# A change to a kernel

A Trainium2 kernel in raw Bass. Each change is traced through the code before it is run; then its result is given, and at the end why.

## The inputs

From the reference program:

~~~python
kernel_name = 'mk_decoder_postln_d1_seqx_r8_706f54'
~~~

The reference program's inputs, by name, type and shape:

~~~text
x: float32 [4, 512, 128]
ctx_1024: float32 [4, 77, 128]
L0_attn_W_in: float32 [642, 128]
L0_attn_conv_w: float32 [384, 1, 4]
L0_attn_conv_b: float32 [384]
L0_attn_A_log: float32 [2]
L0_attn_dt_bias: float32 [2]
L0_attn_D_skip: float32 [2]
L0_attn_W_out: float32 [128, 256]
L0_xattn_Wq: float32 [128, 128]
L0_xattn_bq: float32 [128]
L0_xattn_Wk: float32 [128, 128]
L0_xattn_bk: float32 [128]
L0_xattn_Wv: float32 [128, 128]
L0_xattn_bv: float32 [128]
L0_xattn_Wo: float32 [128, 128]
L0_xattn_bo: float32 [128]
L0_ffn_router_w: float32 [8, 128]
L0_ffn_w1: float32 [8, 256, 128]
L0_ffn_v1: float32 [8, 256, 128]
L0_ffn_w2: float32 [8, 256, 128]
~~~

## The kernel

This version passes the check below. Parts that the changes do not touch are left out, as marked.

~~~python
from contextlib import ExitStack
import numpy as np
import concourse.bass as bass
from concourse import mybir
F32 = mybir.dt.float32
F32R = mybir.dt.float32r
U32 = mybir.dt.uint32
ALU = mybir.AluOpType
ACT = mybir.ActivationFunctionType
AX = mybir.AxisListType
P = 128
NB, L, D = 4, 512, 128
NT = L // P
NS = 64
NC = 3
TAPS = 4
NH = 2
HA, DH, G, J = 16, 8, 4, 4
S = 77
E, FC = 8, 2
U = E * FC
# ... lines 22 to 24 left out
SCALE = float(DH) ** -0.5
CW, CB, ALOG, DTB, DSK, BQ, BK = 0, 12, 15, 17, 19, 21, 25
NSMALL = 29
IDENT, TRI, LAST, ONES, MQ, MK, KEEP, IND, SELC, IOTA = 0, 128, 256, 384, 512, 513, 514, 515, 531, 539
NCST = 547
WZ, WX, WDT = 0, 256, 640
# ... lines 31 to 48 left out
def decoder_kernel(nc, x_feat, x_tok, ctx_feat, small, cst, bo_row, w_in, w_out, wq, wk, wv, wo,
                   router, w1, v1, w2, bv_row, out):
    with ExitStack() as ctx:
# ... lines 52 to 55 left out
        xf = sb("xf", [P, NB * L])
        xfH = sb("xfH", [P, NB * L], F32R)
        xfL = sb("xfL", [P, NB * L], F32R)
# ... lines 59 to 62 left out
        winH = sb("winH", [P, 640], F32R)
        winL = sb("winL", [P, 640], F32R)
# ... lines 65 to 74 left out
        tri = con[:, TRI:TRI + P]
        last = con[:, LAST:LAST + P]
        ones = con[:, ONES:ONES + P]
        cwh = sb("cwh", [P, NC * TAPS + NC])
        sel = sb("sel", [P, HA + E], F32R)
        aexp = sb("aexp", [P, NH])
        dtx = sb("dtx", [P, 5, NB * NT * NH])
        dta = sb("dta", [P, NB * NT * NH])
        sc = sb("sc", [P, NB, 4, NT * NH])
# ... lines 84 to 86 left out
        kst = sb("kst", [P, HA, S], F32R)
        vst = sb("vst", [P, HA, 32])
        scb = sb("scb", [P, 4, NT * NH])
        xt = sb("xt", [P, NT, D])
        raw = sb("raw", [P, NC, TAPS - 1 + L])
        acc = sb("acc", [P, NC, L])
        tap = sb("tap", [P, NC, L])
        xs = sb("xs", [P, NC, L])
# ... lines 95 to 98 left out
        res = [sb(f"res{k}", [P, NT, D]) for k in range(3)]
# ... lines 100 to 105 left out
        qst = sb("qst", [P, G, L], F32R)
# ... lines 107 to 109 left out
        mt = sb("mt", [P, L], F32R)
        pr = sb("pr", [P, 2, J, L])
# ... lines 112 to 130 left out
        y1 = acc
        ecs = pr[0:NS, 0, 0:NH, :]
        clow = pr[0:NS, 0, NH, :]
        x2c = rsum
        q32 = dd
        x1bo = res[0]
        def xtok(h, c):
            return raw[:, h, TAPS - 1 + c * P:TAPS - 1 + (c + 1) * P]
# ... lines 139 to 146 stand in the diff
        c_low, stored = sem("c_low"), sem("stored")
        su = {n: sem(f"su_{n}") for n in (
            "high", "low", "taps", "dt_p", "dt_x", "dt_neg", "dt_exp", "log1p", "dt", "dta", "aexp",
            "cs_p", "cs", "end_p", "end_d", "end_exp", "total", "key_p", "key32", "keyH",
# ... lines 151 to 157 stand in the diff
            res0=1, res1=1, stat0=4, stat1=4, stat2=4, mv0=4, mv1=4, mv2=4,
            norm0=4, norm1=4, norm2=4, x1l=1, qh_r=4, qst_r=4, tmax=16, msplit=3,
            att_r=1, rs_r=1, x2l=1, lgv=13, topv=8, moe_u=U, moe_h=U,
            scb_r=1, tap_add=3, copies=8, mask_r=2, csd_r=2, yg_r=2, bo_r=1, eps0=1, eps1=1, eps2=1, rstd0=1, rstd1=1, rstd2=1,
            yadd=E,
        )
        done = {n: sem(n) for n in counts}
        def reach(eng, name, b, k, alone=False):
            if k <= 0:
                return
            v = counts[name] * b + k
            if not isinstance(v, int):
                if alone:
                    v = eng.to_reg(v)
                    eng.wait_ge(ld_c, 32)
                eng.wait_ge(done[name], v)
            elif v > 0:
                eng.wait_ge(done[name], v)
        def row(b):
            return bass.ds(b * L, L)
        block = ctx.enter_context(nc.Block())
        LAST_TAP = (2, 0, 1)
        AT_CONV, AT_SCAN, AT_GATE, AT_NORM, AT_QUERY, AT_MAX, AT_SCORE = (
# ... lines 181 to 184 left out
        def _(sp):
# ... lines 186 to 194 left out
            sp.dma_start(wout[:, :, :], w_out).then_inc(ld_late, 16)
            sp.dma_start(bo[:, :], bo_row).then_inc(ld_late, 16)
            sp.dma_start(bv[:, :], bv_row).then_inc(ld_late, 16)
            sp.dma_start(wos[:, :], wo).then_inc(ld_late, 16)
            sp.dma_start(wr[:, :], router).then_inc(ld_late, 16)
            sp.dma_start(w1s[:, 0, :], w1).then_inc(ld_moe, 16)
            sp.dma_start(w1s[:, 1, :], v1).then_inc(ld_moe, 16)
            sp.dma_start(w2s[:, :, :], w2).then_inc(ld_moe, 16)
            def load_tokens(b):
                reach(sp, "res0", b - 1, 1)
                sp.dma_start(xt[:, :, :], x_tok[:, b, :, :]).then_inc(ld_tok, 16)
            def lower_c(b):
# ... lines 207 to 212 stand in the diff
                sp.dma_start(out[:, b, :, :], res[2][:, :, :]).then_inc(stored, 16)
            load_tokens(0)
            lower_c(0)
            with sp.Fori(1, NB) as b:
# ... lines 217 to 219 left out
                total = sp.to_reg(16 * b)
                sp.wait_ge(ld_c, 32)
                sp.wait_ge(stored, total)
            store(NB - 1)
            sp.wait_ge(stored, 16 * NB)
        @block.tensor
        def _(pe):
            def split3(o, wH, wL, xH, xL, signal):
                pe.matmul(o, wH, xH, start=True, stop=False)
                pe.matmul(o, wH, xL, start=False, stop=False)
                pe.matmul(o, wL, xH, start=False, stop=True).then_inc(signal, 1)
# ... lines 231 to 237 stand in the diff
                pe.wait_ge(ld_c, 32)
                pe.wait_ge(su["dta"], 2)
                pe.matmul(M[1][:, 0:NB * NT * NH], tri, dta[:, :], start=True, stop=True).then_inc(su["cs_p"], 1)
                pe.wait_ge(su["cs"], 1)
                pe.matmul(M[2][:, 0:NB * NT * NH].rearrange("p (b c) -> p b c", b=NB), last,
                          sc[:, :, 0, :], start=True, stop=True).then_inc(su["end_p"], 1)
            def keys():
                pe.wait_ge(su["high"], 6)
                pe.wait_ge(su["low"], 6)
                pe.wait_ge(su["end_d"], 1)
                pe.wait_ge(su["total"], 1)
                for g in range(G):
                    split3(KB[g][:, 0:NB * S], wkH[:, g * P:(g + 1) * P], wkL[:, g * P:(g + 1) * P],
                           cxH, cxL, su["key_p"])
            def values_in():
                pe.wait_ge(su["key32"], G)
                for b in range(NB):
                    mm = pe.matmul(M[0][0:S, b * D:(b + 1) * D], cx[:, b * S:(b + 1) * S], wvs[:, :],
                                   start=True, stop=True)
                mm.then_inc(su["val_p"], 1)
            def unit(m, u):
                e, f = divmod(u, FC)
                for which in range(2):
                    k = 2 * u + which
                    if k >= 3:
                        reach(pe, "moe_u" if (k - 3) % 2 == 0 else "moe_h", m, (k - 3) // 2 + 1)
                    w = slice(u * P, (u + 1) * P)
                    if k == 0:
                        reach(pe, "x2h", m, 1)
                    pe.matmul(M[k % 3][:, :], w1H[:, which, w], x2H[:, :], start=True, stop=False)
                    pe.matmul(M[k % 3][:, :], w1L[:, which, w], x2H[:, :], start=False, stop=False)
                    if k == 0:
                        reach(pe, "x2l", m, 1)
                    pe.matmul(M[k % 3][:, :], w1H[:, which, w], x2L[:, :], start=False, stop=True).then_inc(done["ab"], 1)
                if u >= 2:
                    down(m, u - 2)
            def down(m, u):
# ... lines 275 to 279 left out
                for t in range(NT):
                    mm = pe.matmul(Y[:, t * D:(t + 1) * D], mt_h[:, u % 3, t * P:(t + 1) * P], w2s[:, u, :],
                                   start=(u % FC == 0 and t == 0), stop=(u % FC == FC - 1 and t == NT - 1))
                mm.then_inc(done["w2d"], 1)
            def logits(b):
                reach(pe, "x2c_r", b, 1)
                for t in range(NT):
                    mm = pe.matmul(Y[:, t * E:(t + 1) * E], x2c[:, t * P:(t + 1) * P], wr[:, :],
                                   start=True, stop=True)
                mm.then_inc(done["logit"], 1)
            def experts_end(m):
                down(m, U - 2)
                down(m, U - 1)
            def units(m, which):
                if m is not None:
                    for u in which:
                        unit(m, u)
            def columns(m):
                reach(pe, "norm1", m, 4)
                for t in range(NT):
                    mm = pe.transpose(F[0][:, t * P:(t + 1) * P], res[1][:, t, :], ident)
                mm.then_inc(done["x2T"], 1)
            def attention_out(b):
                reach(pe, "att_r", b, 1)
                for t in range(NT):
# ... lines 305 to 332 stand in the diff
                                       start=True, stop=True)
                    mm.then_inc(done["csb"], 1)
                reach(pe, "tap0", b, NC)
                reach(pe, "gz_r", b, NH)
                if m is not None:
                    columns(m)
                    unit(m, 0)
                    logits(m)
# ... lines 341 to 347 stand in the diff
                reach(pe, "dd_r", b, 4, alone=True)
                for c in range(NT - 1):
                    mm = pe.transpose(F[1][:, c * NS:(c + 1) * NS], xs[0:NS, 2, c * P:(c + 1) * P], ident[0:NS, 0:NS])
                mm.then_inc(done["btT"], 1)
                pe.wait_ge(c_low, 16 * (b + 1))
                reach(pe, "dd_r", b, 8)
                for c in range(NT):
                    mm = pe.matmul(F[2][:, c * P:(c + 1) * P], xs[0:NS, 2, c * P:(c + 1) * P],
                                   clow[:, c * P:(c + 1) * P], start=True, stop=True)
                mm.then_inc(done["gdot"], 1)
# ... lines 358 to 362 left out
                for h in range(NH):
                    for c in range(NT - 1):
                        mm = pe.matmul(F[(1, 3)[h]][0:NS, c * P:(c + 1) * P], bw[:, h, c, :],
                                       xtok(h, c), start=True, stop=True)
                    mm.then_inc(done["upd"], 1)
                for h in range(NH):
                    reach(pe, "m_r", b, h + 1)
                    reach(pe, "csd_r", b, h + 1)
                    for c in range(NT):
                        o = F[(0, 2)[h]][:, c * P:(c + 1) * P]
                        mm = pe.matmul(o, xtok(h, c), dd[:, h, c * P:(c + 1) * P],
                                       start=True, stop=(c == 0))
                        if c:
                            reach(pe, "s_r", b, NH * c if c < NT - 1 else 6)
                            mm = pe.matmul(o, st[:, h, c - 1, :], ecs[:, h, c * P:(c + 1) * P],
# ... lines 378 to 383 left out
                for t in range(NT):
                    for h in range(NH):
                        mm = pe.matmul(F[1][:, t * D:(t + 1) * D], y1[:, h, t * P:(t + 1) * P],
# ... lines 387 to 392 left out
                for t in range(NT):
                    mm = pe.transpose(F[3][:, t * P:(t + 1) * P], x1[:, t, :], ident)
# ... lines 395 to 402 left out
                for i in range(NT * G):
# ... lines 404 to 410 left out
                    pe.matmul(F[g][:, 0:J * S], qst[:, g, t * P:(t + 1) * P],
                              kst[:, J * g:J * g + J, :].rearrange("p j s -> p (j s)"),
                              start=True, stop=True).then_inc(done["tsc"], 1)
                reach(pe, "msplit", b, 3)
                for t in range(NT):
                    mm = pe.transpose(F[0][0:2 * HA, t * P:(t + 1) * P],
# ... lines 417 to 447 stand in the diff
            front(0, None)
            pe.wait_ge(su["high"], 7)
# ... lines 450 to 452 left out
            pe.wait_ge(su["moeL"], 1)
            pe.wait_ge(su["moeLv"], 1)
# ... lines 455 to 460 stand in the diff
            logits(NB - 1)
            for u in range(1, U):
                unit(NB - 1, u)
            experts_end(NB - 1)
        @block.scalar
        def _(act):
            def setup():
                act.wait_ge(ld_w, 16)
                act.activation(winH[:, WZ:WX], win[:, WZ:WX], ACT.Copy, scale=0.5).then_inc(su["high"], 1)
                act.activation(winH[:, WX:WDT], win[:, WX:WDT], ACT.Copy).then_inc(su["high"], 1)
                act.wait_ge(ld_x0, 16)
                act.activation(xfH[:, 0:L], xf[:, 0:L], ACT.Copy).then_inc(su["high"], 1)
                act.wait_ge(su["taps"], 1)
            def high_parts():
                act.wait_ge(ld_c, 32)
                act.activation(aexp[:, :], sm[:, ALOG:ALOG + NH], ACT.Exp).then_inc(su["aexp"], 1)
                act.wait_ge(ld_ctx, 64)
                act.activation(cxH, cx, ACT.Copy).then_inc(su["high"], 1)
                act.activation(wkH, wqk[:, 1, :], ACT.Copy).then_inc(su["high"], 1)
                act.activation(wqH[:, :], wqk[:, 0, :], ACT.Copy).then_inc(su["high"], 1)
                act.wait_ge(su["dt_neg"], 1)
                act.activation(dtx[:, 1, :], dtx[:, 1, :], ACT.Exp).then_inc(su["dt_exp"], 1)
                act.wait_ge(ld_x, 16)
                act.activation(xfH[:, L:], xf[:, L:], ACT.Copy).then_inc(su["high"], 1)
                act.wait_ge(su["dt_p"], 1)
            def sums():
                act.wait_ge(su["end_d"], 1)
                act.activation(sc[:, :, 2, :], sc[:, :, 2, :], ACT.Exp).then_inc(su["end_exp"], 1)
                act.wait_ge(su["end_p"], 1)
                act.activation(sc[:, :, 3, :], M[2][:, 0:NB * NT * NH].rearrange("p (b c) -> p b c", b=NB),
                               ACT.Exp).then_inc(su["total"], 1)
                act.wait_ge(su["low"], 6)
            def keys():
                for g in range(G):
                    act.wait_ge(su["key_p"], g + 1)
                    if g:
                        act.wait_ge(su["keyS"], g)
                    act.activation(k32, KB[g][:, 0:NB * S], ACT.Identity,
                                   bias=sm[:, BK + g:BK + g + 1]).then_inc(su["key32"], 1)
            def setup_experts():
                act.wait_ge(ld_moe, 48)
                act.activation(w1H[:, 0, :], w1s[:, 0, :], ACT.Copy, scale=0.5).then_inc(su["moeH"], 1)
                act.activation(w1H[:, 1, :], w1s[:, 1, :], ACT.Copy).then_inc(su["moeH"], 1)
                act.activation(w1s[:, 0, :], w1s[:, 0, :], ACT.Copy, scale=0.5).then_inc(su["moeH"], 1)
            def expert_out(m, e):
                reach(act, "w2d", m, FC * e + FC)
                reach(act, "yadd", m, e - 1)
                if e == 0:
                    reach(act, "lgv", m, 13)
                for t in range(NT):
                    i = act.mul(ye[:, e % 2, t * D:(t + 1) * D], Y[:, t * D:(t + 1) * D], lg[:, 5, t, e:e + 1])
                i.then_inc(done["ye_r"], 1)
            def unit(m, u):
                if u >= 4 and u % 2 == 0:
                    expert_out(m, u // 2 - 2)
                reach(act, "ab", m, 2 * u + 1)
                reach(act, "moe_h", m, u - 1)
                act.activation(mt_u[:, u % 2, :], M[2 * u % 3][:, :], ACT.Tanh).then_inc(done["tanh_m"], 1)
            def units(m, which):
                if m is not None:
                    for u in which:
                        unit(m, u)
            def experts_end(m):
                expert_out(m, E - 2)
                expert_out(m, E - 1)
            def columns(m):
                reach(act, "x2T", m, 1)
                act.activation(x2H[:, :], F[0][:, :], ACT.Copy).then_inc(done["x2h"], 1)
                act.copy(x2c[:, :], F[0][:, :]).then_inc(done["x2c_r"], 1)
# ... lines 530 to 535 stand in the diff
                    for h in range(NH):
                        reach(act, "csb", b, h + 1)
                        reach(act, "csd_r", b - 1, 2)
                        act.activation(ecs[:, h, :], F[1 + h][0:NS, :], ACT.Exp).then_inc(done["ecs_r"], 1)
                        for c in range(NT):
                            act.activation(dd[:, h, c * P:(c + 1) * P], F[1 + h][:, c * P:(c + 1) * P], ACT.Relu,
                                           bias=scb[:, 0, NH * c + h:NH * c + h + 1], scale=-1.0).then_inc(done["dd_r"], 1)
                    for h in range(NH):
                        reach(act, "dd_r", b, NT * (h + 1))
                        act.activation(dd[:, h, :], dd[:, h, :], ACT.Exp, scale=-1.0).then_inc(done["dec"], 1)
                def gate():
                    for h in range(NH):
                        reach(act, "proj", b, 4 + h)
                        reach(act, "gz_r", b - 1, 2)
                        act.activation(gz[:, h, :], ZB[h][:, :], ACT.Tanh).then_inc(done["tanh_z"], 1)
                def silu_x():
# ... lines 552 to 582 stand in the diff
                    for c in range(NT):
                        i = act.mul(xtok(h, c), F[(3, 0)[h]][:, c * P:(c + 1) * P],
                                    scb[:, 1, NH * c + h:NH * c + h + 1])
                    i.then_inc(done["xtok_r"], 1)
                reach(act, "btT", b, 1)
                for h in range(NH):
                    for c in range(NT - 1):
                        act.mul(bw[:, h, c, :], F[1][:, c * NS:(c + 1) * NS],
# ... lines 591 to 598 left out
                act.activation(x1H[:, :], F[3][:, :], ACT.Copy).then_inc(done["x1h"], 1)
                for g in range(G):
                    reach(act, "qdot", b, g + 1)
                    reach(act, "qst_r", b, g - 1)
                    act.activation(q32[:, g % 2, :], F[g][:, :], ACT.Identity,
                                   bias=sm[:, BQ + g:BQ + g + 1]).then_inc(done["q32_r"], 1)
                    act.activation(qst[:, g, :], F[g][:, :], ACT.Identity,
                                   bias=sm[:, BQ + g:BQ + g + 1]).then_inc(done["qh_r"], 1)
                units(m, AT_QUERY)
# ... lines 608 to 627 stand in the diff
                unit(NB - 1, u)
            experts_end(NB - 1)
        @block.vector
        def _(dve):
# ... lines 632 to 652 left out
            def setup():
                dve.wait_ge(su["high"], 2)
                dve.scalar_tensor_tensor(winL[:, WZ:WX], win[:, WZ:WX], 0.5, f32(winH[:, WZ:WX]),
                                         ALU.mult, ALU.subtract).then_inc(su["low"], 1)
                dve.tensor_tensor(winL[:, WX:WDT], win[:, WX:WDT], f32(winH[:, WX:WDT]), ALU.subtract).then_inc(su["low"], 1)
                dve.wait_ge(su["high"], 3)
                dve.tensor_tensor(xfL[:, 0:L], xf[:, 0:L], f32(xfH[:, 0:L]), ALU.subtract).then_inc(su["low"], 1)
                dve.wait_ge(ld_c, 32)
                dve.tensor_scalar(cwh[:, :], sm[:, CW:CW + NC * TAPS + NC], 0.5, None, ALU.mult).then_inc(su["taps"], 1)
                dve.wait_ge(su["zero"], 1)
# ... lines 663 to 669 stand in the diff
            def step_sizes():
                log1p()
                dve.scalar_tensor_tensor(sc[:, :, 1, :], dtx[:, 0, :].rearrange("p (b c) -> p b c", b=NB), 0.0,
                                         dtx[:, 1, :].rearrange("p (b c) -> p b c", b=NB),
                                         ALU.max, ALU.add).then_inc(su["dt"], 1)
                dve.wait_ge(su["dt"], 1)
                dve.wait_ge(su["aexp"], 1)
                for b in range(NB):
                    i = dve.scalar_tensor_tensor(
                        dta[:, b * NT * NH:(b + 1) * NT * NH].rearrange("p (t h) -> p t h", h=NH),
                        sc[:, b, 1, :].rearrange("p (t h) -> p t h", h=NH), -1.0, over(aexp[:, :], NT),
                        ALU.mult, ALU.mult)
                i.then_inc(su["dta"], 1)
                dve.wait_ge(su["dta"], 1)
                dve.tensor_scalar(dta[:, :], dta[:, :], UNDERFLOW, None, ALU.max).then_inc(su["dta"], 1)
                dve.wait_ge(su["high"], 6)
                dve.tensor_tensor(cxL, cx, f32(cxH), ALU.subtract).then_inc(su["low"], 1)
                dve.tensor_tensor(wkL, wqk[:, 1, :], f32(wkH), ALU.subtract).then_inc(su["low"], 1)
                dve.tensor_tensor(wqL[:, :], wqk[:, 0, :], f32(wqH[:, :]), ALU.subtract).then_inc(su["low"], 1)
                dve.wait_ge(su["high"], 7)
                dve.tensor_tensor(xfL[:, L:], xf[:, L:], f32(xfH[:, L:]), ALU.subtract).then_inc(su["low"], 1)
            def sums():
                dve.wait_ge(su["cs_p"], 1)
                dve.tensor_copy(sc[:, :, 0, :], M[1][:, 0:NB * NT * NH].rearrange("p (b c) -> p b c", b=NB)).then_inc(su["cs"], 1)
                dve.wait_ge(su["cs"], 1)
                dve.wait_ge(su["end_p"], 1)
                dve.tensor_tensor(sc[:, :, 2, :], M[2][:, 0:NB * NT * NH].rearrange("p (b c) -> p b c", b=NB),
                                  sc[:, :, 0, :], ALU.subtract).then_inc(su["end_d"], 1)
            def keys():
                for g in range(G):
                    dve.wait_ge(su["key32"], g + 1)
                    if g:
# ... lines 702 to 704 left out
                    dve.scalar_tensor_tensor(kst0, f32(kH), con[:, MK:MK + 1], k32,
                                             ALU.mult, ALU.add).then_inc(su["keyS"], 1)
                    dve.wait_ge(su["keyS"], g + 1)
                    dve.tensor_scalar(kc[:, :, g, :], kst0.rearrange("p (b s) -> p b s", b=NB),
                                      con[:, KEEP:KEEP + 1], None, ALU.mult).then_inc(su["key_in"], 1)
# ... lines 710 to 714 left out
            def unit(m, u):
                a, k = M[2 * u % 3], M[(2 * u + 1) % 3]
                reach(dve, "tanh_m", m, u + 1)
                dve.scalar_tensor_tensor(mt_u[:, u % 2, :], mt_u[:, u % 2, :], 1.0, a[:, :],
                                         ALU.add, ALU.mult).then_inc(done["moe_u"], 1)
                reach(dve, "moe_u", m, u + 1)
                reach(dve, "ab", m, 2 * u + 2)
                reach(dve, "w2d", m, u - 2)
                dve.tensor_tensor(mt_h[:, u % 3, :], mt_u[:, u % 2, :], k[:, :], ALU.mult).then_inc(done["moe_h"], 1)
            def units(m, which):
                if m is not None:
                    for u in which:
                        unit(m, u)
# ... lines 728 to 737 left out
            def normalise(k, b, out):
                reach(dve, f"mv{k}", b, NT)
                reach(dve, f"rstd{k}", b, 1)
                for t in range(NT):
                    dve.tensor_scalar(out[:, t, :], res[k][:, t, :], mv[:, k, t, 0:1], rstd[:, k, 1, t:t + 1],
                                      ALU.subtract, ALU.mult).then_inc(done[f"norm{k}"], 1)
            def front(b, m):
                def tap_one(i, k):
                    dve.scalar_tensor_tensor(acc[:, i, :], raw[:, i, k:k + L], cwh[:, TAPS * i + k:TAPS * i + k + 1],
                                             acc[:, i, :], ALU.mult, ALU.add).then_inc(done["conv"], 1)
                def gate():
                    for h in range(NH):
# ... lines 750 to 784 stand in the diff
                units(m, AT_CONV[2:])
                reach(dve, "gdot", b, 1)
                for h in range(NH):
                    reach(dve, "mask_r", b, h + 1)
                    dve.tensor_tensor(dd[:, h, :], dd[:, h, :], F[2][:, :], ALU.mult).then_inc(done["m_r"], 1)
                units(m, AT_SCAN)
# ... lines 791 to 840 left out
                units(m, AT_MAX[1:])
                units(m, AT_SCORE)
                if m is None:
                    dve.wait_ge(su["moeH"], 3)
# ... lines 845 to 856 stand in the diff
                dve.tensor_tensor(res[1][:, :, :], F[0][:, :].rearrange("p (t d) -> p t d", t=NT),
                                  x1bo[:, :, :], ALU.add).then_inc(done["res1"], 1)
                statistics(1, b)
            def low_columns(b):
                reach(dve, "x2h", b, 1)
                reach(dve, "x2c_r", b, 1)
                dve.tensor_tensor(x2L[:, :], F[0][:, :], f32(x2H[:, :]), ALU.subtract).then_inc(done["x2l"], 1)
# ... lines 864 to 871 left out
            def router(b):
# ... lines 873 to 890 left out
                iota = con[:, IOTA:IOTA + E]
# ... lines 892 to 894 left out
                then(dve.tensor_tensor(lg[:, 3, :, :], lg[:, 3, :, :], lg[:, 4, :, :], ALU.add))
                then(dve.tensor_tensor(lg[:, 4, :, :], lg[:, 2, :, :], lg[:, 3, :, :], ALU.mult))
                then(dve.tensor_tensor(lg[:, 5, :, :], lg[:, 4, :, :], per_expert(lmx[:, 3, :]), ALU.mult))
            setup()
# ... lines 899 to 904 stand in the diff
            router_logits(NB - 1)
            router(NB - 1)
            for u in range(U):
                unit(NB - 1, u)
            statistics(2, NB - 1)
            normalise(2, NB - 1, res[2])
        @block.gpsimd
        def _(pool):
            def setup():
                pool.memset(half[:, :], -0.5).then_inc(su["half"], 1)
                pool.memset(raw[:, :, 0:TAPS - 1], 0.0).then_inc(su["zero"], 1)
                pool.memset(kst[:, :, :].bitcast(F32), 0.0).then_inc(su["zero"], 1)
# ... lines 917 to 922 left out
                pool.tensor_copy(sel[:, :], con[:, IND:IND + HA + E]).then_inc(su["sel"], 1)
# ... lines 924 to 926 left out
            def tap_adds(b):
                for i in range(NC):
                    reach(pool, "tap_r", b, i + 1)
                    pool.tensor_tensor(acc[:, i, 1:], acc[:, i, 1:], tap[:, i, 0:L - 1], ALU.add).then_inc(done["tap_add"], 1)
            def static_copies(b):
                if isinstance(b, int):
                    pool.wait_ge(su["key_in"], G)
                    pool.wait_ge(su["val_in"], 1)
# ... lines 935 to 940 stand in the diff
                    rows = slice(32 * j, 32 * j + 32)
                    pool.tensor_copy(kst[rows, j:HA:J, :], kc[rows, b, :, :]).then_inc(done["copies"], 1)
                reach(pool, "copies", b, J)
                for g in range(G):
                    pool.tensor_copy(vst[0:S, J * g:J * g + J, DH * g:DH * g + DH],
                                     vc[:, b, 32 * g:32 * g + 32].rearrange("p (j d) -> p j d", j=J)).then_inc(done["copies"], 1)
# ... lines 947 to 955 left out
            def unit(m, u):
                if u >= 4 and u % 2 == 0:
                    expert_add(m, u // 2 - 2)
            def experts_end(m):
                expert_add(m, E - 2)
                expert_add(m, E - 1)
                deviation(2, m)
            def units(m, which):
                if m is not None:
                    for u in which:
                        unit(m, u)
            def deviation(k, b):
                reach(pool, f"mv{k}", b, NT, alone=True)
                pool.tensor_scalar(rstd[:, k, 0, :], mv[:, k, :, 1], EPS, None, ALU.add).then_inc(done[f"eps{k}"], 1)
# ... lines 970 to 976 stand in the diff
                    pool.wait_ge(su["total"], 1)
                    pool.wait_ge(ld_late, 80)
                pool.tensor_copy(scb[:, :, :], sc[:, b, :, :]).then_inc(done["scb_r"], 1)
# ... lines 980 to 986 stand in the diff
                    reach(pool, "dec", b, h + 1)
                    dd_h = dd[:, h, :].rearrange("p (c q) -> p c q", c=NT)
                    pool.tensor_tensor(dd_h, dd_h, tri.unsqueeze(1).broadcast_to([P, NT, P]), ALU.mult).then_inc(done["mask_r"], 1)
                pool.wait_ge(c_low, 16 * (b + 1))
                for h in range(NH):
                    reach(pool, "ecs_r", b, h + 1)
                    pool.tensor_tensor(ecs[:, h, :], clow[:, :], ecs[:, h, :], ALU.mult).then_inc(done["csd_r"], 1)
                units(m, AT_SCAN)
# ... lines 995 to 1061 left out
~~~

## The check

Each version is built for the chip and then run in the instruction-level simulator with its race detector on. The run must end, and the outputs must be finite and agree with the reference within bounds. A version can fail by a data race, a semaphore race, a deadlock, NaN or inf, wrong values, a read of memory that it has not written, or a refusal by the build. The simulator fills memory that was never written with NaN and refuses most reads of bytes that still belong to an earlier tile. The race detector takes semaphore waits and drains, with what follows from them, as order. Queue order serves between TensorE's matmuls and transposes, except in the row-tile case below; on another engine it does not order a compute instruction's write after an earlier compute instruction's read, whatever the distance. It also counts as data races, when nothing orders them, two engines on one PSUM bank and 32-partition quadrant, reads included; two matmuls from different row tiles of one tiling mode into one bank and quadrant; and two Pool instructions in which different Q7 cores both read or both write the same 16 partitions, the cores being counted from each operand's start partition. A wait on an engine's compute instruction covers its earlier compute instructions. Most reads of SBUF or PSUM bytes last written under another tensor's name are refused, padding included.

## Change 1, to the kernel above

~~~diff
--- before.py
+++ after.py
@@ -139,8 +139,8 @@
         F = [ctx.enter_context(nc.psum_tensor(f"front{i}", [P, 512], F32)) for i in range(4)]
         M = [ctx.enter_context(nc.psum_tensor(f"moe{i}", [P, 512], F32)) for i in range(3)]
         Y = ctx.enter_context(nc.psum_tensor("moe_y", [P, 512], F32))
-        XB = (F[1], M[1], M[2])
-        ZB = (F[3], M[0])
+        XB = (M[0], M[1], M[2])
+        ZB = (M[0], M[1])
         KB = (M[0], M[1], M[2], Y)
         ld_x0, ld_x, ld_tok, ld_late, ld_ctx, ld_w, ld_c, ld_moe = (sem(n) for n in (
             "ld_x0", "ld_x", "ld_tok", "ld_late", "ld_ctx", "ld_w", "ld_c", "ld_moe"))
@@ -151,7 +151,7 @@
             "keyS", "key_in", "val_p", "val_in", "zero", "sel", "moeH", "moeL", "moeLv", "half")}
         counts = dict(
             proj=5, csb=2, xtT=2, btT=1, gdot=1, upd=2, ydot=2, wout_d=1, x1T=1, qdot=4, tsc=16,
-            mT=1, ksc=HA, pv=4, wo_d=1, x2T=1, logit=1, ab=2 * U, w2d=U,
+            mT=1, ksc=HA, pv=4, psum=1, wo_d=1, x2T=1, logit=1, ab=2 * U, w2d=U,
             raw_c=3, tap0=3, tap_r=3, tanh_c=3, tanh_z=2, ecs_r=2, dd_r=8, dec=2, xtok_r=2, x1h=1, q32_r=4, mt_r=1,
             prob=HA, x2h=1, x2c_r=1, lexp=1, tanh_m=U, ye_r=E,
             conv=6, xs_r=3, gz_r=2, bw_r=6, m_r=2, s_r=6, y1_r=2,
@@ -207,6 +207,7 @@
                 reach(sp, "csd_r", b - 1, 2)
                 reach(sp, "gdot", b - 1, 1)
                 reach(sp, "xs_r", b, 1)
+                reach(sp, "pv", b - 1, 3)
                 sp.dma_start(clow[:, :], xs[NS:P, 2, :]).then_inc(c_low, 16)
             def store(b):
                 reach(sp, "norm2", b, 4)
@@ -231,7 +232,7 @@
             def steps():
                 pe.wait_ge(ld_x, 16)
                 for t in range(NB * NT):
-                    mm = pe.matmul(M[0][:, NH * t:NH * t + NH], xf[:, t * P:(t + 1) * P],
+                    mm = pe.matmul(F[0][:, NH * t:NH * t + NH], xf[:, t * P:(t + 1) * P],
                                    win[:, WDT:WDT + NH], start=True, stop=True)
                 mm.then_inc(su["dt_p"], 1)
             def sums():
@@ -305,28 +306,61 @@
                     mm = pe.matmul(F[0][:, t * D:(t + 1) * D], att[:, t * P:(t + 1) * P], wos[:, :],
                                    start=True, stop=True)
                 mm.then_inc(done["wo_d"], 1)
+            def project(bank, b, col):
+                split3(bank[:, :], winH[:, col:col + P], winL[:, col:col + P],
+                       xfH[:, row(b)], xfL[:, row(b)], done["proj"])
+            def project_x(b):
+                for i in range(NC):
+                    project(XB[i], b, WX + i * P)
+            def project_z(b):
+                for h in range(NH):
+                    reach(pe, "tap0", b, h + 1)
+                    project(ZB[h], b, WZ + h * P)
+            def scores(b, h):
+                i = h % 2
+                reach(pe, "prob", b, h - 1)
+                pe.matmul(F[i][0:S, :], kst[:, h, :], qst[:, h // J, :], start=True, stop=False)
+                pe.matmul(F[i][0:S, :], sel[:, h:h + 1].to_broadcast([P, S]), mt[:, :],
+                          start=False, stop=True).then_inc(done["ksc"], 1)
+            def values(b, g):
+                reach(pe, "prob", b, J * g + J)
+                if g == 0:
+                    reach(pe, "copies", b, 8)
+                for j in range(J):
+                    mm = pe.matmul(F[3][32 * j:32 * j + 32, :], ones[:, 32 * g:32 * g + 32], pr[:, g % 2, j, :],
+                                   start=(g == 0), stop=(g == G - 1))
+                if g == G - 1:
+                    mm.then_inc(done["psum"], 1)
+                for j in range(J):
+                    mm = pe.matmul(F[2][32 * j:32 * j + 32, :], vst[:, J * g + j, :], pr[:, g % 2, j, :],
+                                   start=(g == 0), stop=(g == G - 1))
+                mm.then_inc(done["pv"], 1)
+            def second_half(m, b):
+                if b is not None:
+                    project_x(b)
+                for h in range(HA // 2, HA):
+                    scores(m, h)
+                    g, j = divmod(h, J)
+                    if j == J - 1:
+                        values(m, g - 1)
+                    if h == HA - 3 and b is not None:
+                        project_z(b)
+                values(m, G - 1)
             def front(b, m):
-                def project(bank, col):
-                    split3(bank[:, :], winH[:, col:col + P], winL[:, col:col + P],
-                           xfH[:, row(b)], xfL[:, row(b)], done["proj"])
-                def project_z():
-                    for h in range(NH):
-                        project(ZB[h], WZ + h * P)
-                for i in range(NC):
-                    project(XB[i], WX + i * P)
-                if m is not None:
-                    attention_out(m)
-                    project_z()
-                if m is None:
+                if m is not None:
+                    second_half(m, b)
+                else:
+                    project_x(b)
                     steps()
                     pe.wait_ge(su["zero"], 5)
                     pe.wait_ge(su["sel"], 1)
                     pe.wait_ge(su["dt_x"], 1)
-                    project_z()
+                    project_z(b)
                     sums()
                 reach(pe, "scb_r", b, 1)
                 for h in range(NH):
-                    reach(pe, "tap0", b, 1 + h)
+                    if h == 1 and m is not None:
+                        attention_out(m)
                     for c in range(NT):
                         col = scb[:, 0, NH * c + h:NH * c + h + 1]
                         mm = pe.matmul(F[1 + h][:, c * P:(c + 1) * P], col.to_broadcast([P, P]), ident,
@@ -341,7 +375,6 @@
                 units(m, AT_CONV[1:])
                 for h in range(NH):
                     reach(pe, "xs_r", b, h + 2)
-                    reach(pe, "gz_r", b, h + 1)
                     for c in range(NT):
                         mm = pe.transpose(F[(3, 0)[h]][:, c * P:(c + 1) * P], xs[:, h, c * P:(c + 1) * P], ident)
                     mm.then_inc(done["xtT"], 1)
@@ -417,31 +450,14 @@
                                       smHL[:, t, :, :].rearrange("p k h -> p (k h)"), ident)
                 mm.then_inc(done["mT"], 1)
                 reach(pe, "mt_r", b, 1)
-                def scores(h):
-                    i = h % 2
-                    reach(pe, "prob", b, h - 1)
-                    pe.matmul(F[i][0:S, :], kst[:, h, :], qst[:, h // J, :], start=True, stop=False)
-                    pe.matmul(F[i][0:S, :], sel[:, h:h + 1].to_broadcast([P, S]), mt[:, :],
-                              start=False, stop=True).then_inc(done["ksc"], 1)
-                def values(g):
-                    reach(pe, "prob", b, J * g + J)
-                    if g == 0:
-                        reach(pe, "copies", b, 8)
-                    for o, w in ((F[2], lambda h: vst[:, h, :]), (F[3], lambda h: ones[:, 32 * g:32 * g + 32])):
-                        for j in range(J):
-                            mm = pe.matmul(o[32 * j:32 * j + 32, :], w(J * g + j), pr[:, g % 2, j, :],
-                                           start=(g == 0), stop=(g == G - 1))
-                    mm.then_inc(done["pv"], 1)
-                for h in range(HA):
-                    scores(h)
+                for h in range(HA // 2):
+                    scores(b, h)
                     g, j = divmod(h, J)
                     if j == 1:
                         units(m, at_score(g))
-                        if g == 2 and m is not None:
-                            experts_end(m)
-                    if j == J - 1 and g:
-                        values(g - 1)
-                values(G - 1)
+                values(b, 0)
+                if m is not None:
+                    experts_end(m)
             pe.wait_ge(ld_w, 16)
             pe.wait_ge(su["high"], 3)
             pe.wait_ge(su["low"], 3)
@@ -455,6 +471,7 @@
             pe.wait_ge(ld_moe, 48)
             with pe.Fori(1, NB) as b:
                 front(b, b - 1)
+            second_half(NB - 1, None)
             attention_out(NB - 1)
             columns(NB - 1)
             unit(NB - 1, 0)
@@ -530,6 +547,32 @@
             def router(m):
                 reach(act, "lgv", m, 2)
                 act.activation(lg[:, 1, :, :], lg[:, 0, :, :], ACT.Exp).then_inc(done["lexp"], 1)
+            def taps_in(b, i):
+                reach(act, "proj", b, i + 1)
+                reach(act, "conv", b - 1, 6)
+                act.activation(raw[:, i, TAPS - 1:], XB[i][:, :], ACT.Copy).then_inc(done["raw_c"], 1)
+                reach(act, "xs_r", b - 1, 3)
+                act.activation(acc[:, i, :], XB[i][:, :], ACT.Identity,
+                               bias=cwh[:, NC * TAPS + i:NC * TAPS + i + 1],
+                               scale=cwh[:, TAPS * i + 3:TAPS * i + 4]).then_inc(done["tap0"], 1)
+            def tap_before(b, i):
+                reach(act, "raw_c", b, i + 1)
+                act.activation(tap[:, i, :], raw[:, i, TAPS - 1:], ACT.Copy,
+                               scale=cwh[:, TAPS * i + 2:TAPS * i + 3]).then_inc(done["tap_r"], 1)
+            def probability(b, h):
+                g, j = divmod(h, J)
+                reach(act, "ksc", b, h + 1)
+                if g >= 2 and j == 0:
+                    reach(act, "pv", b, g - 1)
+                act.activation(pr[0:S, g % 2, j, :], F[h % 2][0:S, :], ACT.Exp, scale=SCALE).then_inc(done["prob"], 1)
+            def second_half(m, b):
+                for h in range(HA // 2, HA):
+                    k = h - HA // 2
+                    if b is not None and k % 2 == 0 and k < 2 * NC:
+                        taps_in(b, k // 2)
+                    probability(m, h)
+                    if b is not None and k % 2 == 0 and k:
+                        tap_before(b, k // 2 - 1)
             def front(b, m):
                 def decays():
                     reach(act, "scb_r", b, 1)
@@ -552,31 +595,25 @@
                     for k, i in enumerate(LAST_TAP):
                         reach(act, "conv", b, 4 + k)
                         act.activation(xs[:, i, :], acc[:, i, :], ACT.Tanh).then_inc(done["tanh_c"], 1)
-                for i in range(NC):
-                    reach(act, "proj", b, i + 1)
-                    reach(act, "conv", b - 1, 6)
-                    act.activation(raw[:, i, TAPS - 1:], XB[i][:, :], ACT.Copy).then_inc(done["raw_c"], 1)
-                    reach(act, "xs_r", b - 1, 3)
-                    act.activation(acc[:, i, :], XB[i][:, :], ACT.Identity,
-                                   bias=cwh[:, NC * TAPS + i:NC * TAPS + i + 1],
-                                   scale=cwh[:, TAPS * i + 3:TAPS * i + 4]).then_inc(done["tap0"], 1)
-                for i in range(NC):
-                    reach(act, "raw_c", b, i + 1)
-                    act.activation(tap[:, i, :], raw[:, i, TAPS - 1:], ACT.Copy,
-                                   scale=cwh[:, TAPS * i + 2:TAPS * i + 3]).then_inc(done["tap_r"], 1)
-                if m is None:
+                if m is not None:
+                    second_half(m, b)
+                else:
+                    for i in range(NC):
+                        taps_in(b, i)
+                    for i in range(NC):
+                        tap_before(b, i)
                     high_parts()
                     gate()
                     silu_x()
                     sums()
                     decays()
-                else:
+                if m is not None:
                     gate()
+                    silu_x()
                     decays()
                     columns(m)
                     units(m, AT_CONV[0:1])
                     router(m)
-                    silu_x()
                 units(m, AT_CONV[1:])
                 for h in range(NH):
                     reach(act, "xtT", b, h + 1)
@@ -608,20 +645,18 @@
                 units(m, AT_MAX)
                 reach(act, "mT", b, 1)
                 act.activation(mt[0:2 * HA, :], F[0][0:2 * HA, :], ACT.Copy).then_inc(done["mt_r"], 1)
-                for h in range(HA):
+                for h in range(HA // 2):
                     g, j = divmod(h, J)
-                    reach(act, "ksc", b, h + 1)
-                    if g >= 2 and j == 0:
-                        reach(act, "pv", b, g - 1)
-                    act.activation(pr[0:S, g % 2, j, :], F[h % 2][0:S, :], ACT.Exp, scale=SCALE).then_inc(done["prob"], 1)
+                    probability(b, h)
                     if j == 1:
                         units(m, at_score(g))
-                    if j == J - 1 and g in (1, 2) and m is not None:
-                        expert_out(m, E - 3 + g)
+                if m is not None:
+                    experts_end(m)
             setup()
             front(0, None)
             with act.Fori(1, NB) as b:
                 front(b, b - 1)
+            second_half(NB - 1, None)
             columns(NB - 1)
             router(NB - 1)
             for u in range(U):
@@ -663,7 +698,7 @@
             def steps():
                 dve.wait_ge(su["dt_p"], 1)
                 dve.tensor_tensor(dtx[:, 0, :].rearrange("p (t h) -> p t h", h=NH),
-                                  M[0][:, 0:NB * NT * NH].rearrange("p (t h) -> p t h", h=NH),
+                                  F[0][:, 0:NB * NT * NH].rearrange("p (t h) -> p t h", h=NH),
                                   over(sm[:, DTB:DTB + NH], NB * NT), ALU.add).then_inc(su["dt_x"], 1)
                 dve.wait_ge(su["dt_x"], 1)
                 dve.scalar_tensor_tensor(dtx[:, 1, :], dtx[:, 0, :], -1.0, dtx[:, 0, :], ALU.mult, ALU.min).then_inc(su["dt_neg"], 1)
@@ -750,35 +785,37 @@
                         reach(dve, "tanh_z", b, h + 1)
                         dve.scalar_tensor_tensor(gz[:, h, :], gz[:, h, :], 1.0, ZB[h][:, :],
                                                  ALU.add, ALU.mult).then_inc(done["gz_r"], 1)
-                if m is not None:
-                    add_attention(m)
+                def silu_x(k):
+                    i = LAST_TAP[k]
+                    reach(dve, "tanh_c", b, k + 1)
+                    dve.scalar_tensor_tensor(xs[:, i, :], xs[:, i, :], 1.0, acc[:, i, :],
+                                             ALU.add, ALU.mult).then_inc(done["xs_r"], 1)
                 for i in range(NC):
                     reach(dve, "tap_add", b, i + 1)
                     tap_one(i, 1)
-                if m is not None:
-                    normalise(1, m, res[1])
-                    gate()
-                else:
+                if m is None:
                     steps()
                 for i in LAST_TAP:
                     reach(dve, "conv", b, i + 1)
                     tap_one(i, 0)
-                    if i == LAST_TAP[0] and m is not None:
-                        low_columns(m)
-                if m is not None:
+                if m is None:
+                    step_sizes()
+                gate()
+                if m is None:
+                    sums()
+                    for k in range(NC):
+                        silu_x(k)
+                else:
+                    divide(m)
+                    dve.wait_ge(c_low, 16 * b)
+                    silu_x(0)
+                    add_attention(m)
+                    silu_x(1)
+                    silu_x(2)
+                    normalise(1, m, res[1])
+                    low_columns(m)
                     router_logits(m)
-                if m is None:
-                    step_sizes()
-                    gate()
-                units(m, AT_CONV[0:1])
-                if m is None:
-                    sums()
-                if not isinstance(b, int):
-                    dve.wait_ge(c_low, 16 * b)
-                for k, i in enumerate(LAST_TAP):
-                    reach(dve, "tanh_c", b, k + 1)
-                    dve.scalar_tensor_tensor(xs[:, i, :], xs[:, i, :], 1.0, acc[:, i, :],
-                                             ALU.add, ALU.mult).then_inc(done["xs_r"], 1)
+                    unit(m, 0)
                 units(m, AT_CONV[1:2])
                 if m is not None:
                     router(m)
@@ -845,12 +882,13 @@
                     dve.tensor_tensor(w1L[:, 0, :], w1s[:, 0, :], f32(w1H[:, 0, :]), ALU.subtract).then_inc(su["moeL"], 1)
                 if m is not None:
                     statistics(2, m)
-                reach(dve, "pv", b, G)
+                    normalise(2, m, res[2])
+            def divide(b):
+                reach(dve, "psum", b, 1)
                 dve.reciprocal(rsum[:, :], F[3][:, :]).then_inc(done["rs_r"], 1)
                 reach(dve, "rs_r", b, 1)
+                reach(dve, "pv", b, G)
                 dve.tensor_tensor(att[:, :], F[2][:, :], rsum[:, :], ALU.mult).then_inc(done["att_r"], 1)
-                if m is not None:
-                    normalise(2, m, res[2])
             def add_attention(b):
                 reach(dve, "wo_d", b, 1)
                 reach(dve, "bo_r", b, 1)
@@ -899,6 +937,7 @@
             front(0, None)
             with dve.Fori(1, NB) as b:
                 front(b, b - 1)
+            divide(NB - 1)
             add_attention(NB - 1)
             normalise(1, NB - 1, res[1])
             low_columns(NB - 1)
@@ -935,6 +974,7 @@
                     pool.wait_ge(su["zero"], 3)
                     pool.wait_ge(done["rstd0"], 1)
                 else:
+                    reach(pool, "pv", b - 1, G)
                     reach(pool, "scb_r", b, 1)
                 for j in range(J):
                     reach(pool, "copies", b, j)
@@ -970,7 +1010,6 @@
                 reach(pool, f"eps{k}", b, 1)
                 pool.tensor_tensor(rstd[:, k, 1, :], rstd[:, k, 0, :], half[:, :], ALU.pow).then_inc(done[f"rstd{k}"], 1)
             def front(b, m):
-                reach(pool, "pv", b - 1, G)
                 if m is None:
                     tap_adds(b)
                     pool.wait_ge(su["end_exp"], 1)
@@ -980,7 +1019,6 @@
                 if m is not None:
                     tap_adds(b)
                     deviation(1, m)
-                if m is not None:
                     static_copies(b)
                 units(m, AT_CONV)
                 for h in range(NH):
~~~

### Trace

1. Hunks in order.
 - XB becomes M[0..2]; ZB becomes M[0], M[1].
 - Count `psum=1` is added.
 - `lower_c` gains `reach(sp, "pv", b - 1, 3)`.
 - `steps` moves to F[0] on PE and on DVE.
 - PE gets `project_x`, `project_z`, `scores`, `values`, `second_half`; heads 8..15 move into the next trip's front. `attention_out` sits between the two csb halves. The `gz_r` wait before xtT goes.
 - ACT gets `taps_in`, `tap_before`, `probability`, `second_half`; `experts_end` replaces the inline `expert_out`.
 - DVE gets `divide`, a reordered front and `unit(m, 0)`.
 - Pool's `pv` wait moves from the head of front into `static_copies`.

2. Does project_x overwrite M banks still in use by the experts? PE `project_x(b)` writes M[0], M[1], M[2] with no reach in front of it. For m = b-1 in trip b, the previous trip ran `units(m', ...)` and `experts_end(m')`. The last ab units are u=15: k=30 in M[0], k=31 in M[1]; u=14: k=28 in M[1], k=29 in M[2]. `experts_end` runs `down(m, 14)`, `down(m, 15)`, whose lines are partly left out; down reads mt_h, so it must wait on moe_h through 16. Moe_h of u=15 reads M[1] and follows moe_u of u=15 (M[0]) and moe_h of 14 (M[2]). Since a wait on an engine's instruction covers earlier ones, all M readers on DVE are covered; ACT's tanh is covered through moe_u. The first trip's M readers: project_x(1) follows `values_in` on M[0], and keys on M[0..2], whose readers were covered by `key32` >= G; M[0]'s val_p reader is DVE `val_in`. Static copies wait `val_in`, and values(0,0) waits copies 8, so that closes.

3. Does project_z overwrite XB banks too early? `project_z` waits `tap0` b, h+1; tap0 i follows raw_c i on ACT, both reading XB[i]. M[0] and M[1] are covered. In setup `front(0)`, `project_z(0)` follows the same wait, and ACT's `taps_in` 0..2 needs only proj 1..3. Then `sums` writes M[1] (cs_p) and M[2] (end_p). M[1] now holds the z projection of h=1, read by ACT's gate `tanh_z` and DVE's gate `gz_r`. Before the change ZB was F[3], M[0], so M[1] was free.

4. Does `sums` wait for gz_r? PE `sums` waits `ld_c` 32 and `su["dta"]` 2, then writes M[1]. DVE order with m None: steps, taps, `step_sizes()` (which increments dta to 2), then `gate()`, then `sums()`. So dta=2 arrives before DVE's gate reads ZB[1]=M[1]. PE lines 231 to 237 stand in the diff; the printed hunk ends with `def sums():`, and the kernel's listing goes on directly with `pe.wait_ge(ld_c, 32)` and `pe.wait_ge(su["dta"], 2)`. No gz_r wait lies between.

5. Can the collision really happen? 
 Values for front(0):
 - M[1] columns 0..511 receive z for h=1 (proj reaches 5). The only readers are ACT `act.activation(gz[:, h, :], ZB[h][:, :], ACT.Tanh)` and DVE `scalar_tensor_tensor(gz[:, h, :], gz[:, h, :], 1.0, ZB[h][:, :], ...)`.
 - `sums` writes `M[1][:, 0:NB * NT * NH]`, columns 0..31 on all 128 partitions, with start=True.
 - PE reaches it after project_z, which needs only tap0 of 2.
 - When DVE posts dta=2 it still has cxL, wkL, wqL and the second xfL to run, behind waits on high 6 and 7, before gate(). The PE matmul needs nothing further from DVE.
 - The next PE wait on DVE, `su["cs"]`, stands after that matmul, and `gz_r` is first awaited later still, at `reach(pe, "gz_r", b, NH)` before columns.
 No path leads from DVE's gate read of M[1] to PE's write. DVE's `sums` copy, behind cs_p, stands after the gate in DVE order, which does not hold PE back.

6. Is it ordered the other way round, or in different bytes? Both touch bank M[1], all four quadrants, overlapping in columns 0..31. A PE write and a VectorE read on one bank and quadrant must be semaphore-guarded, per the Trainium skill's PSUM page. ACT's tanh_z read is also unguarded against that write: ACT runs its gate after dt_p, and dta=2 depends on `dt_exp` and `aexp`, which ACT issues before the gate, so nothing puts tanh_z before dta=2. If the matmul lands first, gz for h=1 also gets cumulative sums in 32 columns. In the old code ZB was F[3] and M[0], which `sums` never wrote.

7. M[2] for end_p: its XB readers are tap0 3 and raw_c 3 on ACT. high_parts follows taps_in on ACT, and dt_exp leads to dta, so this order holds. The `keys` writes to M[0], M[1] come after `su["total"]`, which ACT posts after gate() and silu_x; silu_x does not read ZB, but `low` 6 and `end_d` come after DVE's gate. That place closes.

8. Does the loop deadlock? For b=1:
 - scores 8..15 need prob h-1.
 - ACT probability 8 needs pv 1 from values(m,0), issued in the earlier trip; probability 12 needs pv 2, from values(m,1) at h=11 after prob 8.
 - project_z at h=13 needs tap0 2, posted before probability 10. ACT's gate then needs proj 5.
 - DVE taps need tap_add from tap_r, which ACT posts inside second_half.
 - DVE divide needs psum 1, whose matmuls run in values(m,3) after prob 16.
 - silu_x(0) needs tanh_c 1, after ACT's gate and conv 4; add_attention needs wo_d, from attention_out after att_r.
 No cycle appears.

9. Bank reuse in F. csb h=0 writes F[1] after prob 16. csb h=1 writes F[2] after attention_out's `att_r`, which covers divide's reads of F[2] and F[3]. attention_out writes F[0] after prob 16. `steps` in F[0] is read by dt_x, which PE awaits before project_z. These hold.

10. SP: `reach(sp, "pv", b - 1, 3)` at b=0 gives 4*(-1)+3 = -1 and emits nothing. At b=1 it asks pv 3, reached when values(m,2) completes; that needs no c_low of trip 1, since DVE waits only 16*b = 16, from lower_c(0). Clow lives in pr index 0, whose last readers are group 2's values, so pv 3 is the matching count.

11. Pool: the `pv` wait now stands in front of the loop's copies into kst and vst, which the scores and values matmuls read; tap_adds touches acc and tap alone. This closes.

12. Forecast: step 5's fault lies in the prologue, on the straight path before the loop, and no schedule supplies the missing order. PE's write of M[1] in `sums` against the gate's reads of M[1] should be reported as a data race before any output can be compared.

Verdict before the run: it fails with a data race (chance of passing: 5 in 100).

### Result

The version failed with a data race.

~~~text
PsumBankConflict: PSUM bank conflict (core 0): PE WRITE(moe1) and the earlier Activation READ(moe1) both use PSUM bank 5, partitions 0-31, and nothing orders them: the earlier instruction is Activation instruction #20 and engine PE is only synchronized with Activation instructions through #17.
Prior Instruction I-1279 : ACT Activation wait:S[proj]>=5 out=[dt.float32@gz_set+512:[[1024, 128], [1, 512]]] in=[dt.float32@moe1_set:[[512, 128], [1, 512]], 0, 1, 0] func=ActivationFunctionType.Tanh  update:S[tanh_z]++1
Current Instruction I-163 :  PE Matmult wait:S[su_dta]>=2 out=[dt.float32@moe1_set:[[512, 128], [1, 32]]] in=[dt.float32@dta_set:[[32, 128], [1, 32]], dt.float32@con_set+128:[[547, 128], [1, 128]]] start_tensor_calc=True stop_tensor_calc=True tile_size=(128, 128) tile_position=(0, 0)  update:S[su_cs_p]++1
~~~

## Trying a fix

Steps 4 to 6 found it: `I-163`, behind `su_dta>=2`, writes `moe1` (bank 5) against `I-1279`, `tanh_z`. PE knows Activation through #17; that read is #20. Waiting for both `gz_r` in `sums` orders both readers and keeps the new `ZB`.

~~~diff
--- before.py
+++ after.py
@@ -239,4 +239,5 @@
                 pe.wait_ge(ld_c, 32)
                 pe.wait_ge(su["dta"], 2)
+                reach(pe, "gz_r", 0, NH)
                 pe.matmul(M[1][:, 0:NB * NT * NH], tri, dta[:, :], start=True, stop=True).then_inc(su["cs_p"], 1)
                 pe.wait_ge(su["cs"], 1)
~~~

`gz_r` at 2 follows both gate reads on DVE, and each waits for `tanh_z`, so both engines have left `M[0]` and `M[1]`. No cycle appears: DVE and ACT run `gate()` before their `sums()`, and PE has already projected z. The main risk is the loop: the left-out `at_score` may give units to groups 2 or 3, which the shortened head loops no longer issue, and a deadlock would then show. Chance of passing: 73 in 100.

The patched version passed the check.

The pass confirms that waiting for `gz_r` at 2 orders the gate's reads of `M[1]` before the `sums` write there, and that the run does not deadlock, which settles the try's guess about the left-out `at_score`; the patched version was not run on a chip. It gives up the overlap of the first `sums` matmul with the gate. An idle `F` bank for that matmul, with DVE's copy reading it there, should also serve.

## Why change 1 failed

The deciding rule is the check's and the Trainium skill's PSUM page: two engines on one bank and quadrant need a semaphore between them. Before the change M[1] was XB[1], whose ACT reads precede `dt_exp`, and ZB was F[3] and M[0]. On a chip results can be harmed: a collision gives an error and wrong reads, and an early matmul would replace 32 columns of z.

The trace in hindsight. The trace's forecast was right. Steps 4 and 5 decided it: `dta` can reach 2 before either gate reads M[1], and PE waits for nothing of the gate before its write. Step 6 covers the ACT Tanh read, the pair that the message names.

Step 3's "so M[1] was free" gives half the reason: M[1] was XB[1], safe because ACT reads it before `dt_exp`. Step 4 lists `steps` before the taps, but three of DVE's six taps come before it; the argument does not turn on that. Step 7 is false in "`low` 6 and `end_d` come after DVE's gate": `low` reaches 3 in setup and 6 at `wqL` in `step_sizes()`, before the gate. Only `end_d` follows it, and that still orders the keys.

Step 2 leans on left-out lines for `down`'s wait. The patched version keeps the code of steps 2 and 8 to 11, so in the simulator those doubts are settled.

To carry over. When a change gives a PSUM bank a new tenant, list every other access to the same quadrants of that bank, one-time setup code included, and check that semaphore waits or drains put each one before or after the tenant's accesses on every other engine. Here that means the setup write must wait for the tenant's last read on both reading engines.
